# A change to a kernel

A Trainium2 kernel in raw Bass. Each change is traced through the code before it is run; then its result is given, and at the end why.

## The inputs

From the reference program:

~~~python
kernel_name = 'mk_lm_tower_d1_tok_ids512_r4_b3e938'
~~~

The reference program's inputs, by name, type and shape:

~~~text
x: int32 [32, 96]
L0_tok_emb: float32 [8000, 128]
L0_tok_Wq: float32 [128, 128]
L0_tok_bq: float32 [128]
L0_tok_Wk: float32 [128, 128]
L0_tok_bk: float32 [128]
L0_tok_Wv: float32 [128, 128]
L0_tok_bv: float32 [128]
L0_tok_attn_scale: float32 [128]
L0_tok_Wo: float32 [128, 128]
L0_tok_bo: float32 [128]
L0_tok_g1: float32 [128]
L0_tok_beta1: float32 [128]
L0_tok_W1: float32 [128, 512]
L0_tok_bf1: float32 [512]
L0_tok_W2: float32 [512, 128]
L0_tok_bf2: float32 [128]
L0_tok_g2: float32 [128]
L0_tok_beta2: float32 [128]
L0_attn_Wq: float32 [1024, 128]
L0_attn_Wk: float32 [1024, 128]
L0_attn_Wv: float32 [1024, 128]
L0_attn_Wo: float32 [128, 1024]
L0_ffn_ln1_g: float32 [128]
L0_ffn_ln1_b: float32 [128]
L0_ffn_Wr: float32 [128, 64]
L0_ffn_codebook: float32 [64, 64]
L0_ffn_W1: float32 [64, 128, 512]
L0_ffn_b1: float32 [64, 512]
L0_ffn_W2: float32 [64, 512, 128]
L0_ffn_b2: float32 [64, 128]
L0_ffn_Ws1: float32 [128, 256]
L0_ffn_bs1: float32 [256]
L0_ffn_Ws2: float32 [256, 128]
L0_ffn_bs2: float32 [128]
L0_ffn_ffln_g: float32 [128]
L0_ffn_ffln_b: float32 [128]
L0_ffn_Wf1: float32 [128, 512]
L0_ffn_bf1: float32 [512]
L0_ffn_Wf2: float32 [512, 128]
L0_ffn_bf2: float32 [128]
~~~

## The kernel

This version passes the check below. Parts that the changes do not touch are left out, as marked.

~~~python
from contextlib import ExitStack
import concourse.bass as bass
import numpy as np
from concourse import mybir
F32 = mybir.dt.float32
I32 = mybir.dt.int32
U32 = mybir.dt.uint32
ACT = mybir.ActivationFunctionType
ALU = mybir.AluOpType
AX = mybir.AxisListType
B, N, D = 32, 96, 128
G = 2
PAIRS = B // G
TN = G * N
T = B * N
VOCAB, DFF, H = 8000, 512, 8
FC = DFF // D
# ... lines 18 to 25 stand in the diff
CPB = N // CROWS
CH = G * CPB
CW = CROWS * N
DEPTH = 3
TRING = 4
POOL_CHUNKS = (1, 6, 9, 10, 13)
BIGS = 18
ACT_BIG = (0, 2, 4, 6, 8, 14, 16)
EPS_TOK, EPS = 1e-6, 1e-5
SCALE = 1.0 / float(D) ** 0.5
# ... lines 36 to 39 left out
WCOLS = 2 * DFF + FC
ROWS = ["bv", "bo", "g1", "beta1", "bf2", "g2", "beta2", "bs2", "fbf2"]
def program(nc, io, out):
    with ExitStack() as ctx:
        def sb(name, shape, dt=F32):
            return ctx.enter_context(nc.sbuf_tensor(name, shape, dt))
        def ps(name):
            return ctx.enter_context(nc.psum_tensor(name, [128, 512], F32))
        tok_dram = nc.dram_tensor("tok_dram", (TOPK * T, D), F32).ap()
        tab_dram = nc.dram_tensor("tab_dram", (TABN, 1), I32).ap()
        eo_dram = nc.dram_tensor("eo_dram", (TOPK * T, D), F32).ap()
        ident = sb("ident", [128, 128])
# ... lines 52 to 55 left out
        iota_e = sb("iota_e", [128, E])
# ... lines 57 to 60 left out
        w1 = sb("w1", [D, DFF])
        w2 = sb("w2", [D, FC, D])
        spread = sb("spread", [128, PAIRS * G * TOPK * D])
# ... lines 64 to 67 left out
        cbT = sb("cbT", [DR, E])
        ws1 = sb("ws1", [D, DSH])
        ws2 = sb("ws2", [D, SC2, D])
        wf1 = sb("wf1", [D, DFF])
        wf2 = sb("wf2", [D, FC, D])
        cols = sb("cols", [D, 7 + FC + SC2 + FC])
        bq, bk, ascale = cols[:, 0:1], cols[:, 1:2], cols[:, 2:3]
        ln1_g, ln1_b, ffln_g, ffln_b = (cols[:, i:i + 1] for i in range(3, 7))
# ... lines 76 to 105 left out
        aT = sb("aT", [D, TN])
        x1 = sb("x1", [N, G, D])
        xn = sb("xn", [N, G, D])
        xg = sb("xg", [N, G, D])
        x1n = sb("x1n", [N, G, D])
        x1b = sb("x1b", [N, G, D])
        x1T = sb("x1T", [D, TN])
        hid = sb("hid", [D, FC, TN])
        x2 = sb("x2", [N, G, D])
        h0 = sb("h0", [N, G, D])
        xa = sb("xa", [N, G, D])
        xaT = sb("xaT", [D, TN])
        gT = sb("gT", [D, H, TN])
# ... lines 119 to 125 left out
        h1 = sb("h1", [N, G, D])
        h1n = sb("h1n", [N, G, D])
        tn = sb("tn", [N, G, D])
        hT = sb("hT", [D, TN])
        rT = sb("rT", [DR, TN])
        lg = sb("lg", [N, G, E])
        top = sb("top", [N, G, 8])
        topi = sb("topi", [N, G, 8], U32)
        topf = sb("topf", [N, G * TOPK])
# ... lines 135 to 137 left out
        wnow = sb("wnow", [N, G, TOPK])
        oh = sb("oh", [N, G, TOPK, E])
        ohs = sb("ohs", [N, G, E])
        cum = sb("cum", [N, E])
        rjunk = sb("rjunk", [N, G * TOPK, E])
        rank = sb("rank", [N, G * TOPK])
        slotf = sb("slotf", [N, G * TOPK])
# ... lines 145 to 151 left out
        vr = sb("vr", [N, G])
        rstd2 = sb("rstd2", [N, G])
        cntf = sb("cntf", [MAXT, E])
        cnti = sb("cnti", [MAXT, E], I32)
        ntf = sb("ntf", [MAXT, E])
        tend = sb("tend", [MAXT, E])
        le = sb("le", [MAXT, E])
        lejunk = sb("lejunk", [MAXT, E])
# ... lines 160 to 188 stand in the diff
        p_v = b_v[0:N, 0:G * D].rearrange("p (g n) -> p g n", g=G)
        p_o = p_v
        p_xT = b_v[:, 256:256 + TN]
        p_y = b_y[0:N, 0:G * D].rearrange("p (g n) -> p g n", g=G)
        p_lg = b_y[0:N, 0:G * E]
        p_rank = b_y[0:N, 128:128 + G * E].rearrange("p (g n) -> p g n", g=G)
        s = {n: ctx.enter_context(nc.semaphore("s_" + n)) for n in [
            "early", "late", "consts", "gate", "raw_mm", "raw_ev", "pool_c", "tab_init", "ids",
            "emb", "xs", "xs_t", "xT", "qkv", "qk_ev", "v_ev", "add_v", "add_p", "tanh", "score",
            "nmax", "exp1", "p1t_ps", "p1T", "aT_ps", "aT", "y", "x1n", "x1b", "x1T_ps", "x1T",
            "big", "big_a", "big_v", "y2", "xa", "xaT_ps", "xaT", "nb2", "exp2", "rs2", "pn",
# ... lines 200 to 217 stand in the diff
                u, p = u + BIGS, p - 1
            if isinstance(p, int) and p < 0:
                return
            emptied(eng, p, u)
        def emptied(eng, p, u):
            if u in ACT_BIG:
                eng.wait_ge(s["big_a"], p * len(ACT_BIG) + ACT_BIG.index(u) + 1)
            else:
                rest = [x for x in range(BIGS) if x not in ACT_BIG]
                eng.wait_ge(s["big_v"], p * len(rest) + rest.index(u) + 1)
        def filled(eng, p, u, alone=False):
            eng.wait_ge(s["big"], p * BIGS + u + 1)
            if alone:
                eng.sem_inc(s["gate"], 1)
        def pipeline(eng, begin, chunk, post, pre, lead, loop=None):
# ... lines 233 to 236 left out
            def body(p, posts, is_last):
                for c in range(CH):
                    if lead is not None:
                        if c + lead < CH:
                            put(p, c + lead)
                        elif not is_last:
                            put(p + 1, c + lead - CH)
                    sides(p, c, posts, not is_last)
                    if lead is None:
# ... lines 246 to 261 left out
            if loop is not None:
                loop.enter(DEPTH + 1)
            with eng.Fori(DEPTH + 1, PAIRS - 1) as p:
                if loop is not None:
                    loop.at(p)
                body(p, every, False)
            if loop is not None:
# ... lines 269 to 274 left out
        def _(sp):
            def load(dst, src, sem):
                sp.dma_start(dst, src).then_inc(sem, 16)
            load(tok_i[:, :], io["x"], s["ids"])
            load(ident[:, :], io["ident"], s["early"])
# ... lines 280 to 290 left out
            load(w1[:, :], io["L0_tok_W1"], s["late"])
            load(w2[:, :, :], io["L0_tok_W2"].rearrange("(c p) n -> p c n", p=D), s["late"])
# ... lines 293 to 300 left out
            sp.wait_ge(s["pool_c"], 1)
            load(tab_dram.rearrange("(p n) a -> p (n a)", p=128), sentinel[:, :], s["tab_init"])
            def store_tokens(p):
                gate(sp, s["tn"], p + 1)
                rows = tok_dram[bass.ds(p * TN * TOPK, TN * TOPK), :]
                for k in range(TOPK):
                    sp.dma_start(rows.rearrange("(g n k) d -> n g k d", g=G, k=TOPK)[:, :, k, :],
                                 tn[:, :, :]).then_inc(s["tn_st"], 16)
            store_tokens(0)
            with sp.Fori(1, PAIRS) as p:
# ... lines 311 to 328 stand in the diff
                for r in range(RING):
                    load_tile(u, r)
            for r in range(RING):
                gate(sp, s_st[r], turns * 16)
            def load_results(p):
                rows = eo_dram[bass.ds(p * TN * TOPK, TN * TOPK), :]
                sp.dma_start(er[:, bass.ds(p, 1), :, :, :].rearrange("n a g k d -> n (a g) (k d)"),
                             rows.rearrange("(g n k) d -> n g (k d)", g=G, k=TOPK)).then_inc(s["er"], 16)
            load_results(0)
            with sp.Fori(1, PAIRS) as p:
                gate(sp, s["er"], 16 * p)
                load_results(p)
            def store_out(p):
                gate(sp, s["of"], p + 1)
                sp.dma_start(out[bass.ds(p * G, G), :, :].rearrange("g n d -> n g d"),
                             of[:, :, :]).then_inc(s["out"], 16)
            store_out(0)
            with sp.Fori(1, PAIRS) as p:
                store_out(p)
            sp.wait_ge(s["out"], 16 * PAIRS)
            sp.wait_ge(s["tn_st"], 16 * TOPK * PAIRS)
        @block.gpsimd
        def _(pool):
            pool.memset(sentinel[:, :], TOPK * T).then_inc(s["pool_c"], 1)
# ... lines 353 to 356 left out
            pool.iota(choice[:, :], [[TOPK * N, B], [1, TOPK]], base=0, channel_multiplier=TOPK)\
                .then_inc(s["pool_c"], 1)
            pool.iota(iota_e[:, :], [[1, E]], base=0, channel_multiplier=0,
# ... lines 360 to 362 left out
            for r in range(RING):
                pool.memset(hrow[r][:, :], 0.0).then_inc(s["pool_c"], 1)
            def gather_emb(p):
                if isinstance(p, int) and p == 0:
                    pool.wait_ge(s["ids"], 17)
                else:
                    gate(pool, s["xs"], p)
                pool.tensor_copy(ei_now[:, :], eidx[:, bass.ds(p * G, G)]).then_inc(s["ei"], 1)
                gate(pool, s["ei"], p + 1)
                for g in range(G):
                    pool.indirect_dma_start(
                        emb_rows[:, g, :], None, io["L0_tok_emb"],
                        bass.IndirectOffsetOnAxis(ap=ei_now[:, g:g + 1].bitcast(U32), axis=0),
                        bounds_check=VOCAB - 1, oob_is_err=False).then_inc(s["emb"], 16)
            def begin(p):
                pass
            def chunk(p, c):
# ... lines 380 to 388 left out
                pool.tensor_tensor(
                    tbuf[:, c % TRING, :].rearrange("p (a m n) -> p a m n", a=QG, m=4),
                    qv.unsqueeze(3).to_broadcast([D, QG, 4, N]),
                    kv.unsqueeze(1).unsqueeze(1).to_broadcast([D, QG, 4, N]), ALU.add).then_inc(s["add_p"], 1)
# ... lines 393 to 403 left out
            def x1_bias(p):
                pool.wait_ge(s["x1n"], p + 1)
                pool.tensor_tensor(x1b[:, :, :], x1n[:, :, :],
                                   row["bf2"][:, :].unsqueeze(1).to_broadcast([N, G, D]),
                                   ALU.add).then_inc(s["x1b"], 1)
            def normalise(k):
                def f(p):
                    pool.wait_ge(s["rs2"], 4 * p + k + 1)
                    v = pr[:, 4 * k:4 * k + 4, :]
                    pool.tensor_tensor(v, v, rs2[:, 4 * k:4 * k + 4].unsqueeze(2).to_broadcast([N, 4, N]),
                                       ALU.mult).then_inc(s["pn"], 1)
                return f
            def keep_h(p):
                gate(pool, s["hT"], p + 1)
                pool.tensor_copy(hall[:, bass.ds(p, 1), :], hT[:, :]).then_inc(s["hcopy"], 1)
            def scatter_ids(p):
                if isinstance(p, int) and p == 0:
                    pool.wait_ge(s["tab_init"], 16)
                gate(pool, s["slot"], p + 1)
                if not (isinstance(p, int) and p == 0):
                    gate(pool, s["scat"], p * 16 * G * TOPK)
                pool.tensor_copy(tid_now[:, :], choice[:, bass.ds(p * G * TOPK, G * TOPK)]).then_inc(s["tid"], 1)
                gate(pool, s["tid"], p + 1)
                scatter_batch(p, 0)
            def scatter_batch(p, g):
                for k in range(TOPK):
                    j = g * TOPK + k
                    pool.indirect_dma_start(
                        tab_dram, bass.IndirectOffsetOnAxis(ap=slot_now[:, j:j + 1].bitcast(U32), axis=0),
                        tid_now[:, j:j + 1], None, bounds_check=TABN - 1,
                        oob_is_err=False).then_inc(s["scat"], 16)
            def scatter_rest(p):
                scatter_batch(p, 1)
            pipeline(pool, begin, chunk,
                     {3: [rstd_of(0)], 4: [x1_bias], 7: [rstd_of(1)], 8: [rstd_of(2)],
                      17: [normalise(0)], 18: [normalise(1)], 19: [normalise(2)], 20: [normalise(3)],
# ... lines 440 to 479 stand in the diff
            rstd_last(0)
            with pool.Fori(1, PAIRS) as p:
                rstd_last(p)
        @block.scalar
        def _(act):
            act.preload_act_table(ACT.Exp)
            act.wait_ge(s["early"], 16 * (6 + len(ROWS)))
            def begin(p):
# ... lines 488 to 496 left out
            def xT_copy(p):
                act.wait_ge(s["xs_t"], p + 1)
                act.activation(xT[:, :], p_xT, ACT.Identity).then_inc(s["xT"], 1)
# ... lines 500 to 505 left out
            def aT_copy(p):
                act.wait_ge(s["aT_ps"], p + 1)
                act.activation(aT[:, :], b_t[:, 0:TN], ACT.Identity).then_inc(s["aT"], 1)
            def x1T_copy(p):
                act.wait_ge(s["x1T_ps"], p + 1)
                act.activation(x1T[:, :], b_t[:, 0:TN], ACT.Identity).then_inc(s["x1T"], 1)
            def relu(p):
                filled(act, p, 0)
                for c in range(2):
                    last = act.activation(hid[:, c, :], big[0][:, c * TN:(c + 1) * TN], ACT.Relu,
                                          bias=bf1[:, c:c + 1])
                last.then_inc(s["big_a"], 1)
            def xaT_copy(p):
                act.wait_ge(s["xaT_ps"], p + 1)
                act.activation(xaT[:, :], b_t[:, 0:TN], ACT.Identity).then_inc(s["xaT"], 1)
            def g_copy(k):
                def f(p):
                    filled(act, p, 2 + k)
                    act.activation(gT[:, 2 * k:2 * k + 2, :].rearrange("p a n -> p (a n)"),
                                   big[(2 + k) % 3][:, 0:2 * TN], ACT.Identity).then_inc(s["big_a"], 1)
                return f
            def vv_copy(k):
                def f(p):
                    filled(act, p, 6 + k)
                    act.activation(vv[:, k // 2, (k % 2) * 512:(k % 2 + 1) * 512],
                                   big[(6 + k) % 3][0:N, :], ACT.Identity).then_inc(s["big_a"], 1)
# ... lines 532 to 540 left out
            def prT_copy(k):
                def f(p):
                    filled(act, p, 14 + k)
                    act.activation(prT[:, 4 * k:4 * k + 4, :].rearrange("p a n -> p (a n)"),
                                   big[(14 + k) % 3][0:N, 0:4 * N], ACT.Identity).then_inc(s["big_a"], 1)
                return f
            def hT_affine(p):
                act.wait_ge(s["hT_ps"], p + 1)
                if not (isinstance(p, int) and p == 0):
                    act.wait_ge(s["hcopy"], p)
                act.activation(hT[:, :], b_t[:, 0:TN], ACT.Identity, bias=ln1_b, scale=ln1_g).then_inc(s["hT"], 1)
            def rT_copy(p):
                act.wait_ge(s["rT_ps"], p + 1)
                act.activation(rT[:, :], b_t[0:DR, 0:TN], ACT.Identity).then_inc(s["rT"], 1)
            def gate_exp(p):
                act.wait_ge(s["gap"], p + 1)
                act.activation(egap[:, :], gap[:, :], ACT.Exp, scale=1.0 / TEMP).then_inc(s["egap"], 1)
            pipeline(act, begin, chunk,
                     {0: [exp1], 2: [aT_copy], 5: [x1T_copy], 6: [relu], 10: [xaT_copy],
                      11: [g_copy(0)], 12: [g_copy(2)], 13: [vv_copy(0)], 14: [vv_copy(2)],
                      16: [exp2(0)], 17: [exp2(1)], 18: [prT_copy(0), exp2(2)], 19: [exp2(3)],
                      20: [prT_copy(2)], 27: [hT_affine], 28: [rT_copy], 30: [gate_exp]},
                     {10: [xT_copy]}, 1)
# ... lines 564 to 582 stand in the diff
                    last = act.activation(sh[:, c, :], b_t[:, c * TN:(c + 1) * TN], ACT.Silu,
                                          bias=bs1[:, c:c + 1])
                last.then_inc(s["sh"], 1)
            def silu_last(p):
                for c in range(FC):
                    if c % 2 == 0:
                        act.wait_ge(s["f1"], 2 * p + c // 2 + 1)
                    last = act.activation(fh[:, c, :], big[c // 2][:, (c % 2) * TN:(c % 2 + 1) * TN],
                                          ACT.Silu, bias=fbf1[:, c:c + 1])
# ... lines 592 to 595 left out
            with act.Fori(2, PAIRS) as p:
# ... lines 597 to 600 left out
        def _(dve):
            class Chain:
                count, base, first = 0, None, 0
                def link(self, ins):
                    self.count += 1
                    ins.then_inc(s["chain"], 1)
                def now(self):
                    return self.count if self.base is None else self.base + self.count
                def wait(self):
                    dve.wait_ge(s["chain"], self.now())
                def gate(self):
                    gate(dve, s["chain"], self.now())
                def enter(self, p):
                    self.start, self.first = self.count, p
                def at(self, p):
# ... lines 616 to 624 left out
            ch.link(dve.tensor_scalar(neg_f[:, :], tok_f[:, :], 0.0, float(VOCAB), ALU.is_lt, ALU.mult))
            ch.wait()
            ch.link(dve.tensor_tensor(tok_f[:, :], tok_f[:, :], neg_f[:, :], ALU.add))
            ch.wait()
            dve.tensor_scalar(eidx[:, :], tok_f[:, :], 0.0, float(VOCAB - 1), ALU.max, ALU.min).then_inc(s["ids"], 1)
            dve.wait_ge(s["early"], 16 * (6 + len(ROWS)))
            dve.wait_ge(s["pool_c"], 8 + RING)
            dve.tensor_scalar(bs2q[:, :], row["bs2"][:, :], SHARED, None, ALU.mult)
            dve.tensor_copy(apad[:, 31:32], ascale).then_inc(s["consts"], 1)
            def begin(p):
# ... lines 635 to 639 left out
                dve.tensor_scalar(kT[:, :], b_qk[:, TN:2 * TN], bk, None, ALU.add).then_inc(s["qk_ev"], 1)
# ... lines 641 to 643 left out
            def chunk(p, c):
# ... lines 645 to 651 left out
                dve.tensor_tensor(
                    tbuf[:, c % TRING, :].rearrange("p (a m n) -> p a m n", a=QG, m=4),
                    qv.unsqueeze(3).to_broadcast([D, QG, 4, N]),
                    kv.unsqueeze(1).unsqueeze(1).to_broadcast([D, QG, 4, N]), ALU.add).then_inc(s["add_v"], 1)
            def v_copy(p):
                dve.wait_ge(s["qkv"], p + 1)
                dve.tensor_tensor(vrow[:, :, :], p_v, row["bv"][:, :].unsqueeze(1).to_broadcast([N, G, D]),
                                  ALU.add).then_inc(s["v_ev"], 1)
# ... lines 660 to 663 left out
            def x_rows(p):
                dve.wait_ge(s["emb"], 16 * G * (p + 1))
                dve.scalar_tensor_tensor(xs[:, :, :], emb_rows[:, :, :], float(np.float32(D) ** np.float32(0.5)),
                                         pe_rows[:, :].unsqueeze(1).to_broadcast([N, G, D]),
                                         ALU.mult, ALU.add).then_inc(s["xs"], 1)
                dve.wait_ge(s["xs"], p + 1)
                dve.tensor_tensor(res[:, bass.ds(p, 1), :, :].rearrange("p a g d -> p (a g) d"), xs[:, :, :],
                                  row["bo"][:, :].unsqueeze(1).to_broadcast([N, G, D]), ALU.add).then_inc(s["res"], 1)
# ... lines 672 to 674 left out
            def p1T_copy(p):
# ... lines 676 to 678 left out
                dve.tensor_copy(p1T[:, :, :].rearrange("p g n -> p (g n)"), b_t[0:N, 0:TN]).then_inc(s["p1T"], 1)
            def ln_stats(x, eps, mv=mv, ve=ve, done="ve"):
# ... lines 681 to 688 left out
                dve.tensor_scalar(ve[:, :], mv[:, :, 1], eps, None, ALU.add).then_inc(s[done], 1)
# ... lines 690 to 712 left out
            def x1_norm(p):
                ch.link(ln_apply(p, 0, x1, xn))
                gamma_beta("g1", "beta1", x1n).then_inc(s["x1n"], 1)
# ... lines 716 to 732 left out
            def xa_norm(p):
                ln_apply(p, 2, h0, xa).then_inc(s["xa"], 1)
            def g_copy(k):
                def f(p):
                    filled(dve, p, 2 + k)
                    dve.tensor_copy(gT[:, 2 * k:2 * k + 2, :].rearrange("p a n -> p (a n)"),
                                    big[(2 + k) % 3][:, 0:2 * TN]).then_inc(s["big_v"], 1)
                return f
            def vv_copy(k):
                def f(p):
                    filled(dve, p, 6 + k)
                    dve.tensor_copy(vv[:, k // 2, (k % 2) * 512:(k % 2 + 1) * 512],
                                    big[(6 + k) % 3][0:N, :]).then_inc(s["big_v"], 1)
                return f
            def mask_max(k):
                def f(p):
# ... lines 749 to 757 left out
                    dve.tensor_scalar(nb2[:, 4 * k:4 * k + 4], mx2[:, 4 * k:4 * k + 4], -SCALE, None,
                                      ALU.mult).then_inc(s["nb2"], 1)
# ... lines 760 to 765 left out
            def prT_copy(k):
                def f(p):
                    filled(dve, p, 14 + k)
                    dve.tensor_copy(prT[:, 4 * k:4 * k + 4, :].rearrange("p a n -> p (a n)"),
                                    big[(14 + k) % 3][0:N, 0:4 * N]).then_inc(s["big_v"], 1)
# ... lines 771 to 776 left out
            def h1_norm(p):
# ... lines 778 to 786 left out
                dve.tensor_scalar(ve2[:, :], vr[:, :], EPS, None, ALU.add).then_inc(s["ve2"], 1)
                dve.tensor_tensor(res[:, bass.ds(p, 1), :, :].rearrange("p a g d -> p (a g) d"),
                                  h1[:, :, :], h1n[:, :, :], ALU.add).then_inc(s["res"], 1)
            def tn_rows(p):
                dve.wait_ge(s["rstd2"], 2 * p + 2)
                if not (isinstance(p, int) and p == 0):
                    dve.wait_ge(s["tn_st"], 16 * TOPK * p)
# ... lines 794 to 808 left out
            def one_hot(p):
# ... lines 810 to 819 left out
                dve.tensor_tensor(ohs[:, :, :], oh[:, :, 0, :], oh[:, :, 1, :], ALU.add).then_inc(s["oh"], 1)
            def gate_weights(p):
# ... lines 822 to 828 left out
                dve.tensor_scalar(wts[:, bass.ds(p, 1), :].rearrange("p a j -> p (a j)"),
                                  wnow[:, :, :].rearrange("p g k -> p (g k)"), 1.0, None,
                                  ALU.mult).then_inc(s["res"], 1)
            def ranks(p):
# ... lines 833 to 839 left out
                ch.link(dve.tensor_tensor(cum[:, :], cum[:, :], ohs[:, 0, :], ALU.add))
                ch.wait()
                ch.link(dve.tensor_tensor(cum[:, :], cum[:, :], ohs[:, 1, :], ALU.add))
                ch.wait()
                ch.link(dve.scalar_tensor_tensor(slotf[:, :], topf[:, :], float(T), rank[:, :], ALU.mult, ALU.add))
                ch.wait()
                if not (isinstance(p, int) and p == 0):
                    dve.wait_ge(s["scat"], p * 16 * G * TOPK)
                dve.tensor_scalar(slot_now[:, :], slotf[:, :], 1.0, None, ALU.mult).then_inc(s["slot"], 1)
            def products():
                for i in range(4):
                    dve.wait_ge(s["raw_mm"], i + 1)
                    bank = [big[0], big[1], big[2], b_t][i]
                    dst = (mh if i < 2 else vo)[:, (i % 2) * 512:(i % 2 + 1) * 512]
                    dve.tensor_copy(dst, bank[:, :]).then_inc(s["raw_ev"], 1)
            def pre_or_products(p):
                x_rows(p)
                if isinstance(p, int) and p == 1:
# ... lines 858 to 868 left out
            ch.link(dve.tensor_scalar(cnti[:, :], b_t[0:MAXT, 0:E], float(TILE - 1), None, ALU.add))
            ch.wait()
            ch.link(dve.tensor_scalar(cnti[:, :], cnti[:, :], TILE.bit_length() - 1, None, ALU.logical_shift_right))
# ... lines 872 to 875 left out
            ch.link(dve.tensor_tensor_scan(tend[:, :], cntf[:, :], ntf[:, :], 0.0, ALU.mult, ALU.add))
            ch.wait()
            ch.link(dve.tensor_scalar(le[:, :], tend[:, :], iota_t[0:MAXT, 0:1], None, ALU.is_le))
            ch.wait()
            ch.link(dve.tensor_reduce(tcol[:, 0:1], le[:, :], AX.X, ALU.add))
            ch.link(dve.tensor_tensor_reduce(lejunk[:, :], le[:, :], ntf[:, :], 1.0, 0.0, ALU.mult, ALU.add,
                                             tcol[:, 1:2]))
            ch.wait()
            ch.link(dve.tensor_scalar(tinfo[:, 0:1], tcol[:, 0:1], float(E - 1), None, ALU.min))
# ... lines 885 to 895 stand in the diff
                                             ALU.mult, ALU.add))
            ch.wait()
# ... lines 898 to 938 stand in the diff
                                           None, ALU.mult))
                dve.wait_ge(s["er"], 16 * (p + 1))
                ch2.wait()
                for g in range(G):
                    last = dve.scalar_tensor_tensor(hm1[:, g, :], er[:, bass.ds(p, 1), g, 0, :].rearrange("p a d -> p (a d)"), wl[:, 2 * g:2 * g + 1],
                                                    bs2q[:, :], ALU.mult, ALU.add)
                ch2.link(last)
                ch2.wait()
                for g in range(G):
                    last = dve.scalar_tensor_tensor(hm2[:, g, :], er[:, bass.ds(p, 1), g, 1, :].rearrange("p a d -> p (a d)"), wl[:, 2 * g + 1:2 * g + 2],
                                                    hm1[:, g, :], ALU.mult, ALU.add)
# ... lines 950 to 952 left out
                ch2.link(dve.scalar_tensor_tensor(hm[:, :, :], p_y, SHARED, hm2[:, :, :], ALU.mult, ALU.add))
                ch2.wait()
                for g in range(G):
                    last = dve.bn_stats(stat[:, g, :], hm[:, g, :])
                ch2.link(last)
                ch2.gate()
# ... lines 959 to 962 left out
                dve.tensor_scalar(ve[:, :], mv[:, :, 1], EPS, None, ALU.add).then_inc(s["fve"], 1)
                ch2.link(dve.tensor_tensor(rh2[:, :, :], hm[:, :, :],
                                           res[:, bass.ds(p, 1), :, :].rearrange("p a g d -> p (a g) d"), ALU.add))
                dve.wait_ge(s["frstd"], p + 1)
                for g in range(G):
                    last = dve.tensor_scalar(fn[:, g, :], hm[:, g, :], mv[:, g, 0:1], rstd[:, g:g + 1],
                                             ALU.subtract, ALU.mult)
                last.then_inc(s["fn"], 1)
            def f_affine(p):
                dve.wait_ge(s["fT_ps"], p + 1)
                dve.tensor_scalar(fT[:, :], b_v[:, 0:TN], ffln_g, ffln_b, ALU.mult, ALU.add).then_inc(s["fT"], 1)
            def keep_rh(p):
                if not (isinstance(p, int) and p == 0):
                    dve.wait_ge(s["of"], p)
                ch2.wait()
                ch2.link(dve.tensor_tensor(rh[:, :, :], rh2[:, :, :],
                                           row["fbf2"][:, :].unsqueeze(1).to_broadcast([N, G, D]), ALU.add))
            def output(p):
                dve.wait_ge(s["f2"], p + 1)
                ch2.wait()
                if not (isinstance(p, int) and p == 0):
                    dve.wait_ge(s["out"], 16 * p)
                dve.tensor_tensor(of[:, :, :], b_s[0:N, 0:G * D].rearrange("p (g n) -> p g n", g=G),
                                  rh[:, :, :], ALU.add).then_inc(s["of"], 1)
            class Chain2(Chain):
                def at(self, p):
# ... lines 989 to 1016 left out
        def _(pe):
# ... lines 1018 to 1077 left out
            def project1(p):
                pe.wait_ge(s["aT"], p + 1)
# ... lines 1080 to 1084 left out
            def x1_turn(p):
                pe.wait_ge(s["x1n"], p + 1)
# ... lines 1087 to 1089 left out
            def ffn1(p):
                pe.wait_ge(s["x1T"], p + 1)
                for c in range(FC):
# ... lines 1093 to 1096 left out
                    if c % 2:
                        last.then_inc(s["big"], 1)
# ... lines 1099 to 1111 left out
            def heads_g(k):
                def f(p):
# ... lines 1114 to 1119 left out
                    last.then_inc(s["big"], 1)
                return f
            def heads_v(k):
                def f(p):
                    big_freed(pe, p, 6 + k)
                    g = k // 2
                    pe.matmul(big[(6 + k) % 3][0:N, :], xaT[:, g * N:(g + 1) * N],
                              vo[:, (k % 2) * 512:(k % 2 + 1) * 512], start=True, stop=True).then_inc(s["big"], 1)
                return f
            def scores(k):
                def f(p):
# ... lines 1131 to 1138 left out
                    last.then_inc(s["big"], 1)
                return f
            def pr_turn(k):
                def f(p):
# ... lines 1143 to 1147 left out
                    last.then_inc(s["big"], 1)
                return f
            def attend2(k):
                def f(p):
                    if k == 0:
                        pe.wait_ge(s["v_ev"], min(p + 3, PAIRS) if isinstance(p, int) else p + 3)
# ... lines 1154 to 1161 left out
            def tn_turn(p):
                pe.wait_ge(s["tn"], p + 1)
                pe.wait_ge(s["xaT"], min(p + 2, PAIRS) if isinstance(p, int) else p + 2)
                for g in range(G):
                    last = pe.transpose(b_t[:, g * N:(g + 1) * N], tn[:, g, :], ident[0:N, 0:N])
                last.then_inc(s["hT_ps"], 1)
            def router(p):
                pe.wait_ge(s["hT"], p + 1)
                pe.matmul(b_t[0:DR, 0:TN], wr[:, :], hT[:, :], start=True, stop=True).then_inc(s["rT_ps"], 1)
            def logits(p):
                pe.wait_ge(s["rT"], p + 1)
                pe.wait_ge(s["ve"], 3 * min(p + 1, PAIRS - 1) + 2 if isinstance(p, int) else 3 * p + 5)
                for g in range(G):
                    last = pe.matmul(p_lg[:, g * E:(g + 1) * E], rT[:, g * N:(g + 1) * N], cbT[:, :],
# ... lines 1176 to 1185 left out
            def pre_turn(p):
                xs_turn(p)
                if isinstance(p, int) and p == 1:
                    products()
            pipeline(pe, begin, chunk,
                     {1: [p1_turn], 2: [attend1], 3: [project1], 5: [x1_turn], 6: [ffn1], 7: [ffn2],
                      10: [xa_turn], 11: [heads_g(0), heads_g(1)], 12: [heads_g(2), heads_g(3)],
                      13: [heads_v(0), heads_v(1)], 14: [heads_v(2), heads_v(3)], 15: [scores(0)],
                      16: [scores(1)], 17: [scores(2)], 18: [scores(3), pr_turn(0)],
                      19: [pr_turn(1), attend2(0)], 20: [pr_turn(2), attend2(1)],
                      21: [pr_turn(3), attend2(2)], 22: [attend2(3)], 27: [tn_turn], 28: [router],
                      29: [logits], 31: [ranks]},
                     {10: [pre_turn], 11: [qkv]}, None)
# ... lines 1199 to 1211 stand in the diff
                t = u * RING + r
                if not (isinstance(t, int) and t == 0):
                    pe.wait_ge(s["hbT"], t)
                pe.wait_ge(s_h[r], 16 * (u + 1))
                pe.transpose(b_t[:, 0:TILE], hrow[r][:, :], ident[:, :]).then_inc(s["tr"], 1)
            def expert1(u, r):
                t = u * RING + r
# ... lines 1219 to 1268 stand in the diff
                for c in range(SC2):
                    last = pe.matmul(b_t[:, c * TN:(c + 1) * TN], ws1[:, c * D:(c + 1) * D],
                                     hall[:, bass.ds(p, 1), :].rearrange("p a n -> p (a n)"),
                                     start=True, stop=True)
                last.then_inc(s["sh_ps"], 1)
            def shared2(p):
                pe.wait_ge(s["sh"], p + 1)
                if not (isinstance(p, int) and p == 0):
# ... lines 1277 to 1282 left out
            def f_turn(p):
                pe.wait_ge(s["fn"], p + 1)
                for g in range(G):
                    last = pe.transpose(b_v[:, g * N:(g + 1) * N], fn[:, g, :], ident[0:N, 0:N])
                last.then_inc(s["fT_ps"], 1)
            def last1(p):
                pe.wait_ge(s["fT"], p + 1)
                if not (isinstance(p, int) and p == 0):
                    pe.wait_ge(s["fa"], p)
                for c in range(FC):
                    last = pe.matmul(big[c // 2][:, (c % 2) * TN:(c % 2 + 1) * TN], wf1[:, c * D:(c + 1) * D],
                                     fT[:, :], start=True, stop=True)
                    if c % 2:
                        last.then_inc(s["f1"], 1)
            def last2(p):
                pe.wait_ge(s["fa"], p + 1)
                if not (isinstance(p, int) and p == 0):
                    pe.wait_ge(s["of"], p)
                for g in range(G):
                    for c in range(FC):
                        last = pe.matmul(b_s[0:N, g * D:(g + 1) * D], fh[:, c, g * N:(g + 1) * N], wf2[:, c, :],
                                         start=(c == 0), stop=(c == FC - 1))
                last.then_inc(s["f2"], 1)
            pe.wait_ge(s["eo"], turns * RING)
            pe.sem_inc(s["gate"], 1)
# ... lines 1308 to 1321 left out
def _inputs(inputs):
# ... lines 1323 to 1339 left out
    w1 = f["L0_ffn_W1"]
    w2 = f["L0_ffn_W2"].reshape(E, FC, D, D).transpose(0, 2, 1, 3).reshape(E, D, DFF)
# ... lines 1342 to 1364 left out
~~~

## The check

Each version is built for the chip and then run in the instruction-level simulator with its race detector on. The run must end, and the outputs must be finite and agree with the reference within bounds. A version can fail by a data race, a semaphore race, a deadlock, NaN or inf, wrong values, a read of memory that it has not written, or a refusal by the build. The simulator fills memory that was never written with NaN and refuses most reads of bytes that still belong to an earlier tile. The race detector takes semaphore waits and drains, with what follows from them, as order. Queue order serves between TensorE's matmuls and transposes, except in the row-tile case below; on another engine it does not order a compute instruction's write after an earlier compute instruction's read, whatever the distance. It also counts as data races, when nothing orders them, two engines on one PSUM bank and 32-partition quadrant, reads included; two matmuls from different row tiles of one tiling mode into one bank and quadrant; and two Pool instructions in which different Q7 cores both read or both write the same 16 partitions, the cores being counted from each operand's start partition. A wait on an engine's compute instruction covers its earlier compute instructions. Most reads of SBUF or PSUM bytes last written under another tensor's name are refused, padding included.

## Change 1, to the kernel above

~~~diff
--- before.py
+++ after.py
@@ -18,8 +18,8 @@
 E, DR, TOPK, DSH = 64, 64, 2, 256
 SC2 = DSH // D
 TILE = 128
-RING = 3
-MAXT = (T * TOPK - E) // TILE + E + 1
+RING = 4
+MAXT = -(-((T * TOPK - E) // TILE + E) // RING) * RING
 TABN = E * T
 QG = N // 32
 CROWS = 12
@@ -160,29 +160,25 @@
         tcol = sb("tcol", [MAXT, 8])
         ui = sb("ui", [MAXT, 1], I32)
         uii = sb("uii", [MAXT, 1], I32)
-        tinfo = sb("tinfo", [MAXT, 5])
-        ttab = sb("ttab", [1, 2 * MAXT + 3], I32)
+        tinfo = sb("tinfo", [MAXT, 4])
+        ttab = sb("ttab", [1, MAXT + 3], I32)
+        trow = sb("trow", [MAXT, 1], I32)
+        idrows = sb("idrows", [MAXT, TILE], I32)
+        idf = sb("idf", [MAXT, TILE])
         wbuf = sb("wbuf", [D, RING, WCOLS])
         b2buf = sb("b2buf", [1, RING, D])
         iall = sb("iall", [TILE, MAXT], I32)
         igather = sb("igather", [TILE, RING], I32)
         iscatter = sb("iscatter", [TILE, RING], I32)
         hrow = [sb(f"hrow{r}", [TILE, D]) for r in range(RING)]
-        hbT = sb("hbT", [D, RING, TILE])
-        act_h = sb("act_h", [D, RING, DFF])
+        hbT = sb("hbT", [D, 2, TILE])
+        act_h = sb("act_h", [D, 2, DFF])
         eo = [sb(f"eo{r}", [TILE, D]) for r in range(RING)]
         er = spread[0:N, :].rearrange("p (a g k d) -> p a g k d", a=PAIRS, g=G, k=TOPK)
         wl = sb("wl", [N, G * TOPK])
         sh = sb("sh", [D, SC2, TN])
-        hm1 = sb("hm1", [N, G, D])
-        hm2 = sb("hm2", [N, G, D])
-        hm = sb("hm", [N, G, D])
-        rh = sb("rh", [N, G, D])
-        rh2 = sb("rh2", [N, G, D])
-        fn = sb("fn", [N, G, D])
-        fT = sb("fT", [D, TN])
-        fh = sb("fh", [D, FC, TN])
         of = sb("of", [N, G, D])
+        hm1, hm2, hm, rh, rh2, fn, fT, fh = x1, x2, h1, x1n, xg, xn, aT, hid
         b_s, b_qk, b_v, b_t, b_y = ps("b_s"), ps("b_qk"), ps("b_v"), ps("b_t"), ps("b_y")
         big = [ps("big0"), ps("big1"), ps("big2")]
         p_score = b_s[0:N, 0:TN].rearrange("p (g n) -> p g n", g=G)
@@ -200,18 +196,20 @@
             "o", "tn", "tn_st", "hT_ps", "hT", "hcopy", "rT_ps", "rT", "lg", "gap", "egap", "oh",
             "rank_ps", "rank", "slot", "tid", "ei", "scat", "ve", "rstd", "ve2", "rstd2", "chain", "res",
             "cnt", "tinfo", "trow", "ttab",
-            "w0", "w1", "w2", "i0", "i1", "i2", "h0", "h1", "h2", "st0", "st1", "st2",
+            "idrows", "idf", "ids_t", "iall", "cg", "cs",
+            *[f"{n}{r}" for n in ("w", "h", "st") for r in range(RING)],
             "tr", "hbT", "g1", "silu", "g2", "eo",
             "er", "copied", "sh_ps", "sh", "ys", "hm", "rh", "fve", "frstd", "fn", "fT_ps", "fT", "f1",
             "fa", "f2", "of", "out"]}
-        s_w, s_i, s_h, s_st = [s["w0"], s["w1"], s["w2"]], [s["i0"], s["i1"], s["i2"]], [s["h0"], s["h1"], s["h2"]], [s["st0"], s["st1"], s["st2"]]
+        s_w, s_h, s_st = ([s[f"{n}{r}"] for r in range(RING)] for n in ("w", "h", "st"))
         block = ctx.enter_context(nc.Block())
         def gate(eng, sem, value):
             eng.wait_ge(sem, value)
             eng.sem_inc(s["gate"], 1)
         def turns_less(eng, n):
-            at = 2 * MAXT + n
-            return eng.value_load(ttab[0:1, at:at + 1], min_val=RING - n, max_val=MAXT // RING - n)
+            at = MAXT + n
+            return eng.value_load(ttab[0:1, at:at + 1], min_val=T * TOPK // TILE // RING - n,
+                                  max_val=MAXT // RING - n)
         def big_freed(eng, p, u):
             u = u - 3
             if u < 0:
@@ -311,18 +309,13 @@
                 store_tokens(p)
             sp.wait_ge(s["ttab"], 1)
             turns = turns_less(sp, 0)
-            sp.wait_ge(s["scat"], 16 * TOPK * B)
             def load_tile(u, r, again=True):
                 t = u * RING + r
                 if again:
                     gate(sp, s["g2"], t - RING + 1)
                 e = sp.value_load(ttab[0:1, bass.ds(t, 1)], min_val=0, max_val=E - 1)
-                off = sp.value_load(ttab[0:1, bass.ds(MAXT + t, 1)], min_val=0, max_val=TABN - TILE)
                 sp.dma_start(wbuf[:, r, :], io["wpack"][bass.ds(e, 1), :, :]).then_inc(s_w[r], 16)
                 sp.dma_start(b2buf[0:1, r, :], io["L0_ffn_b2"][bass.ds(e, 1), :]).then_inc(s_w[r], 16)
-                if again:
-                    gate(sp, s_h[r], u * 16)
-                sp.dma_start(iall[:, bass.ds(t, 1)], tab_dram[bass.ds(off, TILE), :]).then_inc(s_i[r], 16)
             for r in range(RING):
                 load_tile(0, r, again=False)
             with sp.Fori(1, turns) as u:
@@ -440,40 +433,53 @@
                       24: [rstd2_of(0)], 25: [rstd2_of(1)], 28: [keep_h], 37: [scatter_ids],
                       44: [scatter_rest]},
                      {6: [gather_emb]}, 3)
+            pool.wait_ge(s["scat"], 16 * TOPK * B)
+            pool.wait_ge(s["tinfo"], 1)
+            pool.indirect_dma_start(
+                idrows[:, :], None, tab_dram.rearrange("(a b) n -> a (b n)", b=TILE),
+                bass.IndirectOffsetOnAxis(ap=trow[:, :].bitcast(U32), axis=0),
+                bounds_check=TABN // TILE - 1, oob_is_err=False).then_inc(s["idrows"], 16)
             pool.wait_ge(s["ttab"], 1)
             turns = turns_less(pool, 0)
             pool.wait_ge(s["tn_st"], 16 * TOPK * PAIRS)
             def gather_tile(u, r, again=True):
                 t = u * RING + r
-                gate(pool, s_i[r], (u + 1) * 16)
+                gate(pool, s["cg"], t + 1)
                 if again:
                     gate(pool, s["tr"], t - RING + 1)
-                pool.tensor_copy(igather[:, r:r + 1], iall[:, bass.ds(t, 1)]).then_inc(s["copied"], 1)
-                if again:
-                    gate(pool, s["copied"], 2 * t - RING + 1)
-                else:
-                    pool.wait_ge(s["copied"], t + 1)
                 pool.indirect_dma_start(
                     hrow[r][:, :], None, tok_dram,
                     bass.IndirectOffsetOnAxis(ap=igather[:, r:r + 1].bitcast(U32), axis=0),
                     bounds_check=TOPK * T - 1, oob_is_err=False).then_inc(s_h[r], 16)
-            def scatter_tile(u, r, after):
+            def scatter_tile(u, r):
                 t = u * RING + r
+                gate(pool, s["cs"], t + 1)
                 gate(pool, s["eo"], t + 1)
-                pool.tensor_copy(iscatter[:, r:r + 1], iall[:, bass.ds(t, 1)]).then_inc(s["copied"], 1)
-                gate(pool, s["copied"], after + 1)
                 pool.indirect_dma_start(
                     eo_dram, bass.IndirectOffsetOnAxis(ap=iscatter[:, r:r + 1].bitcast(U32), axis=0),
                     eo[r][:, :], None, bounds_check=TOPK * T - 1, oob_is_err=False).then_inc(s_st[r], 16)
             for r in range(RING):
                 gather_tile(0, r, again=False)
-            with pool.Fori(1, turns) as u:
-                for r in range(RING):
-                    gather_tile(u, r)
-                    scatter_tile(u - 1, r, 2 * (u * RING + r) - RING + 1)
-            last = turns_less(pool, 1)
+            gather_tile(1, 0)
+            gather_tile(1, 1)
+            gather_tile(1, 2)
+            scatter_tile(0, 0)
+            gather_tile(1, 3)
+            scatter_tile(0, 1)
+            with pool.Fori(2, turns) as u:
+                gather_tile(u, 0)
+                scatter_tile(u - 2, 2)
+                gather_tile(u, 1)
+                scatter_tile(u - 2, 3)
+                gather_tile(u, 2)
+                scatter_tile(u - 1, 0)
+                gather_tile(u, 3)
+                scatter_tile(u - 1, 1)
+            before, last = turns_less(pool, 2), turns_less(pool, 1)
+            scatter_tile(before, 2)
+            scatter_tile(before, 3)
             for r in range(RING):
-                scatter_tile(last, r, 2 * RING * last + RING + r)
+                scatter_tile(last, r)
             def rstd_last(p):
                 pool.wait_ge(s["fve"], p + 1)
                 pool.tensor_tensor(rstd[:, :], ve[:, :], neghalf[:, :], ALU.pow).then_inc(s["frstd"], 1)
@@ -564,19 +570,44 @@
             act.preload_act_table(ACT.Silu)
             act.wait_ge(s["ttab"], 1)
             turns = turns_less(act, 0)
-            def silu(u, r):
+            def silu(u, r, after=True):
                 t = u * RING + r
                 act.wait_ge(s["g1"], t + 1)
                 for c in range(FC):
-                    last = act.activation(act_h[:, r, c * TILE:(c + 1) * TILE],
-                                          big[r][:, c * TILE:(c + 1) * TILE], ACT.Silu,
+                    last = act.activation(act_h[:, r % 2, c * TILE:(c + 1) * TILE],
+                                          big[r % 2][:, c * TILE:(c + 1) * TILE], ACT.Silu,
                                           bias=wbuf[:, r, 2 * DFF + c:2 * DFF + c + 1])
                 last.then_inc(s["silu"], 1)
+            def gather_index(u, r):
+                if not isinstance(u, int):
+                    gate(act, s_h[r], 16 * u)
+                elif u > 0:
+                    act.wait_ge(s_h[r], 16 * u)
+                act.activation(igather[:, r:r + 1], iall[:, bass.ds(u * RING + r, 1)], ACT.Identity)\
+                    .then_inc(s["cg"], 1)
+            def scatter_index(u, r):
+                if not isinstance(u, int):
+                    gate(act, s_st[r], 16 * u)
+                elif u > 0:
+                    act.wait_ge(s_st[r], 16 * u)
+                act.activation(iscatter[:, r:r + 1], iall[:, bass.ds(u * RING + r, 1)], ACT.Identity)\
+                    .then_inc(s["cs"], 1)
+            act.wait_ge(s["iall"], 1)
             for r in range(RING):
+                gather_index(0, r)
+            for r in range(RING):
+                gather_index(1, r)
+                scatter_index(0, r)
                 silu(0, r)
-            with act.Fori(1, turns) as u:
+            with act.Fori(1, turns - 1) as u:
                 for r in range(RING):
+                    gather_index(u + 1, r)
+                    scatter_index(u, r)
                     silu(u, r)
+            last = turns_less(act, 1)
+            for r in range(RING):
+                scatter_index(last, r)
+                silu(last, r)
             def silu_shared(p):
                 act.wait_ge(s["sh_ps"], p + 1)
                 for c in range(SC2):
@@ -885,11 +916,10 @@
             ch.link(dve.tensor_tensor(tcol[:, 2:3], iota_t[0:MAXT, 0:1], tcol[:, 1:2], ALU.subtract))
             ch.link(dve.tensor_scalar(ui[:, :], tend[:, E - 1:E], float(RING - 1), 1.0 / RING, ALU.add, ALU.mult))
             ch.wait()
-            ch.link(dve.tensor_scalar(tcol[:, 3:4], tcol[:, 2:3], float(TILE), None, ALU.mult))
+            ch.link(dve.scalar_tensor_tensor(tcol[:, 3:4], tinfo[:, 0:1], float(T // TILE), tcol[:, 2:3],
+                                             ALU.mult, ALU.add))
             ch.wait()
-            ch.link(dve.scalar_tensor_tensor(tcol[:, 4:5], tinfo[:, 0:1], float(T), tcol[:, 3:4], ALU.mult, ALU.add))
-            ch.wait()
-            dve.tensor_scalar(tinfo[:, 1:2], tcol[:, 4:5], float(TABN - TILE), None, ALU.min)
+            dve.tensor_scalar(trow[:, :], tcol[:, 3:4], float(TABN // TILE - 1), None, ALU.min)
             ch.link(dve.tensor_copy(tcol[:, 5:6], ui[:, :]))
             ch.wait()
             ch.link(dve.scalar_tensor_tensor(tcol[:, 6:7], tcol[:, 5:6], float(-RING), tend[:, E - 1:E],
@@ -898,41 +928,40 @@
             ch.link(dve.tensor_scalar(tcol[:, 7:8], tcol[:, 6:7], float(-RING), None, ALU.is_le))
             ch.wait()
             for n in range(3):
-                last = dve.tensor_scalar(tinfo[:, 2 + n:3 + n], tcol[:, 5:6], tcol[:, 7:8], float(n),
+                last = dve.tensor_scalar(tinfo[:, 1 + n:2 + n], tcol[:, 5:6], tcol[:, 7:8], float(n),
                                          ALU.subtract, ALU.subtract)
             last.then_inc(s["tinfo"], 1)
             dve.wait_ge(s["trow"], 1)
-            dve.tensor_copy(ttab[0:1, :], b_y[0:1, 0:2 * MAXT + 3]).then_inc(s["ttab"], 1)
+            dve.tensor_copy(ttab[0:1, :], b_y[0:1, 0:MAXT + 3]).then_inc(s["ttab"], 1)
             dve.wait_ge(s["ttab"], 1)
             turns = turns_less(dve, 0)
+            dve.wait_ge(s["idrows"], 16)
+            dve.tensor_copy(idf[:, :], idrows[:, :]).then_inc(s["idf"], 1)
+            dve.wait_ge(s["ids_t"], 1)
+            dve.tensor_copy(iall[:, :], b_v[:, 0:MAXT]).then_inc(s["iall"], 1)
             def hb_affine(u, r):
                 t = u * RING + r
                 dve.wait_ge(s["tr"], t + 1)
-                dve.tensor_scalar(hbT[:, r, :], b_t[:, 0:TILE], ln1_g, ln1_b, ALU.mult, ALU.add).then_inc(s["hbT"], 1)
-            def eo_copy(u, r, again=True):
+                dve.tensor_scalar(hbT[:, r % 2, :], b_t[:, 0:TILE], ln1_g, ln1_b, ALU.mult, ALU.add)\
+                    .then_inc(s["hbT"], 1)
+            def eo_copy(u, r):
                 t = u * RING + r
                 dve.wait_ge(s["g2"], t + 1)
-                if again:
+                if not (isinstance(u, int) and u == 0):
                     dve.wait_ge(s_st[r], 16 * u)
-                dve.tensor_copy(eo[r][:, :], [b_s, b_qk, b_v][r][:, 0:D]).then_inc(s["eo"], 1)
-            hb_affine(0, 0)
-            hb_affine(0, 1)
-            hb_affine(0, 2)
-            eo_copy(0, 0, again=False)
-            hb_affine(1, 0)
-            eo_copy(0, 1, again=False)
-            hb_affine(1, 1)
-            eo_copy(0, 2, again=False)
-            hb_affine(1, 2)
-            eo_copy(1, 0)
+                dve.tensor_copy(eo[r][:, :], [b_s, b_qk][r % 2][:, 0:D]).then_inc(s["eo"], 1)
+            def turn(u, before):
+                for r in range(RING):
+                    hb_affine(u, r)
+                    if r >= 2:
+                        eo_copy(u, r - 2)
+                    elif before is not None:
+                        eo_copy(before, r + 2)
+            turn(0, None)
+            turn(1, 0)
             with dve.Fori(2, turns) as u:
-                hb_affine(u, 0)
-                eo_copy(u - 1, 1)
-                hb_affine(u, 1)
-                eo_copy(u - 1, 2)
-                hb_affine(u, 2)
-                eo_copy(u, 0)
-            for r in (1, 2):
+                turn(u, u - 1)
+            for r in (2, 3):
                 eo_copy(turns_less(dve, 1), r)
             def mixture(p):
                 ch2.link(dve.tensor_scalar(wl[:, :], wts[:, bass.ds(p, 1), :].rearrange("p a j -> p (a j)"), 1.0,
@@ -1199,13 +1228,13 @@
             pe.wait_ge(s["slot"], PAIRS)
             pe.matmul(b_t[0:MAXT, 0:E], ones[:, 0:MAXT], cum[:, :], start=True, stop=True).then_inc(s["cnt"], 1)
             pe.wait_ge(s["tinfo"], 1)
-            for i in range(2):
-                pe.matmul(b_y[0:1, i * MAXT:(i + 1) * MAXT], tinfo[:, i:i + 1], ident[0:MAXT, 0:MAXT],
-                          start=True, stop=True)
+            pe.matmul(b_y[0:1, 0:MAXT], tinfo[:, 0:1], ident[0:MAXT, 0:MAXT], start=True, stop=True)
             for i in range(3):
-                last = pe.matmul(b_y[0:1, 2 * MAXT + i:2 * MAXT + i + 1], tinfo[:, 2 + i:3 + i],
+                last = pe.matmul(b_y[0:1, MAXT + i:MAXT + i + 1], tinfo[:, 1 + i:2 + i],
                                  ident[0:MAXT, 0:1], start=True, stop=True)
             last.then_inc(s["trow"], 1)
+            pe.wait_ge(s["idf"], 1)
+            pe.transpose(b_v[:, 0:MAXT], idf[:, :], ident[0:MAXT, 0:MAXT]).then_inc(s["ids_t"], 1)
             pe.wait_ge(s["ttab"], 1)
             turns = turns_less(pe, 0)
             def tile_turn(u, r):
@@ -1219,50 +1248,40 @@
                 pe.wait_ge(s["hbT"], t + 1)
                 pe.wait_ge(s_w[r], 32 * (u + 1))
                 for c in range(FC):
-                    last = pe.matmul(big[r][:, c * TILE:(c + 1) * TILE], wbuf[:, r, c * D:(c + 1) * D],
-                                     hbT[:, r, :], start=True, stop=True)
+                    last = pe.matmul(big[r % 2][:, c * TILE:(c + 1) * TILE], wbuf[:, r, c * D:(c + 1) * D],
+                                     hbT[:, r % 2, :], start=True, stop=True)
                 last.then_inc(s["g1"], 1)
-            def expert2(u, r, before=None):
+            def expert2(u, r, before):
                 t = u * RING + r
                 pe.wait_ge(s["silu"], t + 1)
-                if before is not None:
-                    pe.wait_ge(s["eo"], before * RING + r + 1)
-                elif not isinstance(u, int):
-                    pe.wait_ge(s["eo"], t - RING + 1)
-                o = [b_s, b_qk, b_v][r][:, 0:D]
+                if r:
+                    if not (isinstance(t, int) and t < 2):
+                        pe.wait_ge(s["eo"], t - 1)
+                elif before is not None:
+                    pe.wait_ge(s["eo"], before * RING + RING - 1)
+                o = [b_s, b_qk][r % 2][:, 0:D]
                 for c in range(FC):
-                    pe.matmul(o, act_h[:, r, c * TILE:(c + 1) * TILE], wbuf[:, r, DFF + c * D:DFF + (c + 1) * D],
-                              start=(c == 0), stop=False)
+                    pe.matmul(o, act_h[:, r % 2, c * TILE:(c + 1) * TILE],
+                              wbuf[:, r, DFF + c * D:DFF + (c + 1) * D], start=(c == 0), stop=False)
                 pe.matmul(o, ones[0:1, 0:TILE], b2buf[0:1, r, :], start=False, stop=True).then_inc(s["g2"], 1)
+            def turn(u, before, after):
+                for r in range(RING):
+                    expert1(u, r)
+                    if r < RING - 1:
+                        tile_turn(u, r + 1)
+                    elif after is not None:
+                        tile_turn(after, 0)
+                    if r:
+                        expert2(u, r - 1, before)
+                    elif before is not None:
+                        expert2(before, RING - 1, None)
             tile_turn(0, 0)
-            expert1(0, 0)
-            tile_turn(0, 1)
-            expert1(0, 1)
-            tile_turn(0, 2)
-            expert2(0, 0)
-            expert1(0, 2)
-            tile_turn(1, 0)
-            expert2(0, 1)
+            turn(0, None, 1)
             with pe.Fori(1, turns - 1) as u:
-                expert1(u, 0)
-                tile_turn(u, 1)
-                expert2(u - 1, 2)
-                expert1(u, 1)
-                tile_turn(u, 2)
-                expert2(u, 0)
-                expert1(u, 2)
-                tile_turn(u + 1, 0)
-                expert2(u, 1)
-            u, before = turns_less(pe, 1), turns_less(pe, 2)
-            expert1(u, 0)
-            tile_turn(u, 1)
-            expert2(before, 2)
-            expert1(u, 1)
-            tile_turn(u, 2)
-            expert2(u, 0, before)
-            expert1(u, 2)
-            expert2(u, 1, before)
-            expert2(u, 2, before)
+                turn(u, u - 1, u + 1)
+            last, before = turns_less(pe, 1), turns_less(pe, 2)
+            turn(last, before, None)
+            expert2(last, RING - 1, before)
             def shared1(p):
                 if not (isinstance(p, int) and p == 0):
                     pe.wait_ge(s["sh"], p)
~~~

### Trace

1. Hunks in order.
- RING 3→4, MAXT formula.
- `tinfo`, `ttab` shrink; `trow`, `idrows`, `idf` added; `hbT`, `act_h` become two slots; eight last-phase buffers become aliases of `x1, x2, h1, x1n, xg, xn, aT, hid`.
- Semaphores: `i*` removed; `idrows, idf, ids_t, iall, cg, cs` and a fourth `w/h/st` added; `turns_less` offset and minimum.
- SP: the per-tile index load and its waits go.
- Pool: one gather of table rows into `idrows`; gathers and scatters reordered.
- ACT: index copies into `igather`, `iscatter`; two-bank `silu`.
- DVE: `trow`, `idf`, `iall`; new eo order.
- PE: smaller table matmuls, a transpose into `b_v`, two-bank experts.

2. Sizes. T*TOPK = 6144; (6144-64)//128 = 47, +64 = 111, rounded up to fours: MAXT = 112, as before. At most 111 tiles exist, so turns ≤ 28 = MAXT//4; at least 48 tiles, so turns ≥ 12, the minimum in `turns_less`. Does `ui` round safely? For tend = 4k the value k+0.75 may become k+1; then tend-4(k+1) = -4 triggers `is_le` -RING and one is subtracted. For 4k+3 a tie rounding up gives -5, also corrected. Closed.

3. SBUF growth per partition: wbuf +4112, b2buf, hrow, eo +512 each, idrows and idf +512 each; hbT -512, act_h -2048; aliases remove 6*1024 + 768 + 3072 = 9984. The net is a decrease.

4. Table row. `tcol[:, 3:4]` = e*24 + index within the expert; T/TILE = 24, and a tab_dram row of 128 entries is exactly a tile. Inputs `tinfo[:, 0:1]` and `tcol[:, 2:3]` are linked and precede a `ch.wait()`. `trow` carries no increment: can the Pool DMA read it early? It waits `tinfo` ≥ 1, raised by a later DVE instruction; a wait covers earlier ones. The clip at 1535 keeps every index in bounds, so all 112 rows of `idrows` are written. Padding tiles have e = 63 and t-total, as the old offset had; such a duplicate writes the same values.

5. Does the row gather see all scatters? Each pair issues 4 scatters of 16; 16 pairs give 1024 = `16 * TOPK * B`. Closed. DVE waits `idrows` ≥ 16, converts to fp32 (ids ≤ 6144, exact), and PE waits `idf` before `pe.transpose(b_v[:, 0:MAXT], idf[:, :], ident[0:MAXT, 0:MAXT])`: [112,128] to [128,112], 448 bytes of one bank. The Trainium skill's PSUM page gives fp32 output for an fp32 transpose. `iall` is read after `ids_t`. Cycle? Pool needs `tinfo`; DVE then needs PE's `trow`, then `idrows`; PE needs `idf` only after issuing `trow`. None. Earlier `b_v` readers on DVE precede `idf`; ACT's `p_xT` read belongs to the finished tower. Later `f_turn` waits `fn`, after the `iall` copy.

6. ttab has 115 columns: 112 experts plus three counts from tinfo columns 1..3. PE writes columns 0..114 of b_y, DVE copies 115. `turns_less` reads 112+n. Agrees.

7. PE order by tile t: expert1(t), turn(t+1), expert2(t-1).
- Prologue: turn 0, E1 0, turn 1, E1 1, turn 2, E2 0, E1 2, turn 3, E2 1, E1 3, turn 4, E2 2.
- Trip u=1: E1 4, turn 5, E2 3, E1 5, turn 6, E2 4, and so on.
- Last: expert1(last,3), no turn, expert2(last,2), then expert2(last,3). Every tile appears once.

8. Two-slot reuse. Does expert1(t) overwrite `big[t%2]` before silu(t-2) reads it? Expert2(t-2), earlier on PE, waited `silu` ≥ t-1. Does hb_affine(t) overwrite hbT read by expert1(t-2)? It waits `tr` ≥ t+1, and that transpose follows expert1(t-1) on PE. Does silu(t) overwrite act_h read by expert2(t-2)? `g1` ≥ t+1 follows expert2(t-2). Output banks: expert2(t) waits `eo` ≥ t-1, so tile t-2 has been copied; for r=0 the formula before*4+3 at t=4 gives 3 = t-1. For t=0,1 no copy is outstanding. `b_t` is protected by `hbT` ≥ t. No bank has two engines at once.

9. wbuf. `gate(sp, s["g2"], t - RING + 1)` makes tile t-4 finished, silu's bias read included since expert2 waits for it. Two loads give 32 per use, matching `32 * (u + 1)`.

10. Pool order: gathers 0..6, scatter 0, gather 7, scatter 1, then gather t followed by scatter t-6 (u=2: gather 8, scatter 2, gather 9, scatter 3, gather 10, scatter 4, gather 11, scatter 5). After the last trip remain (turns-2; 2,3) and (turns-1; 0..3), exactly the tail. Gathers wait `cg` ≥ t+1 and `tr` ≥ t-3: hrow has been read.

11. ACT order: gather indices 0..3, then per t: gather index t+4, scatter index t, silu t. `cg` and `cs` thus count in tile order. The loop ends at turns-2 and writes gather index up to turns-1; the tail lacks only scatter and silu. The largest column is 27*4+3 = 111. igather reuse waits s_h ≥ 16u (gather u-1 landed); iscatter waits s_st ≥ 16u. Can a later DMA meet those waits? Gather u is issued only after `cg` from that wait, scatter u after `cs`; PE's 16(u+1) wait precedes the transpose that releases gather u+1. One DMA on each of `s_h[r]` and `s_st[r]` is in flight, in keeping with the Trainium skill's DMA page: one semaphore per in-flight slot.

12. Is an int32 Identity on ACT exact? The skill's ScalarE page gives fp32 compute; 6144 is exact, and Pool issues its DMAs after ACT's semaphore. The skill does not name int32 for ACTIVATE, so some doubt stays with the build.

13. Deadlock. ACT step t waits gather t and scatter t-4. Scatter t-4 follows gather t+2, which needs cg t+3 (ACT step t-2) and transpose t-2. It needs eo of tile t-4, whose DVE predecessor is hb_affine(t-2), and g2 of t-4, whose predecessors are turn(t-2) and expert1(t-3); none needs ACT beyond silu(t-4). DVE's eo_copy(t-2) waits scatter t-6, behind gather t, which hb_affine(t) already required. PE's turn(t+1) needs gather t+1, behind scatter t-6. Every edge goes to earlier work. DVE eo order is 0,1 in turn 0; 2,3,4,5 in turn 1; tail 2,3 of the last: complete.

14. Aliases. Shapes match each use: [N,G,D], [D,TN], [D,FC,TN]. Pool's last read of `x1n` and PE's of `xn`-derived data, `aT` and `hid` lie in the finished tower; DVE has since waited `trow`, `idrows` and `g2`. ACT writes `hid` as fh only after PE's `f1`. All eight names stay distinct in the last phase, and names of the tensors are unchanged by a Python alias, so no foreign-name read arises. The left-out Chain lines cannot be checked.

15. Hrow memsets: DVE waits `8 + RING`, and `tinfo` carries that to Pool before gather 0. Last phase: PE waits `eo` for all tiles and SP waits every s_st at turns*16 before reading eo_dram.

16. No fault was found. The riskiest new access is ACT rewriting igather and iscatter under DMAs, closed by `gate(act, s_h[r], 16 * u)` and `gate(act, s_st[r], 16 * u)`. Remaining doubt is the int32 activation and unseen lines. The forecast is a pass.

Verdict before the run: it passes the check (chance of passing: 82 in 100).

### Result

The version failed with a data race.

~~~text
RaceCondition: Single-core race (core 0)
WRITE(eo_dram) without proper synchronization with prior op WRITE(eo_dram) that updates s_st0 to 336, but this WRITE only waited on s_st0 >= 320. Both are SDMA packets (numbered per (queue, engine) ring, over the whole run, in the order their producers registered them): prior is packet #261 on SWDGE queue 0 (qPoolDynamic) engine 0; current is packet #262 on SWDGE queue 0 (qPoolDynamic) engine 0: same ring (engine 0), but no packet from #261 up to (not including) #262 carries DMB or WB, and a bit on the later packet itself orders nothing before it. Remedy: DMB or WB on the earlier packet (or on [cut]
Prior Instruction I-1078 :  PL DMACopy out=[dt.float32@eo_dram_set:[[128, 6144], [1, 128]]] in=[dt.float32@eo0_set:[[128, 128], [1, 128]], dt.uint32@iscatter_set:[[4, 128], [1, 1]], R[Pool_val_6143_1076]] queue=qPoolDynamic mode=Copy oob_is_err=False cce_op=AluOpType.bypass single_packet=False ant_dge_precooked=False  update:S[s_st0]+=16
Current Instruction I-1087 :  PL DMACopy out=[dt.float32@eo_dram_set:[[128, 6144], [1, 128]]] in=[dt.float32@eo1_set:[[128, 128], [1, 128]], dt.uint32@iscatter_set+1:[[4, 128], [1, 1]], R[Pool_val_6143_1085]] queue=qPoolDynamic mode=Copy oob_is_err=False cce_op=AluOpType.bypass single_packet=False ant_dge_precooked=False  update:S[s_st1]+=16
~~~

## Trying a fix

Two scatters write common rows of `eo_dram`. The prior one brings `s_st0` to 336 = 16*21, so it is `scatter_tile(last, 0)`, tile 80; the current one, on `eo1`, is tile 81. Its order reaches only `s_st0` >= 320, through `scatter_index`. Real tiles hold distinct ids, so tile 81 is padding and the total is 81. There `le` is 1 for all 64 experts; the clip gives expert 63, and `tcol[:, 2:3]` is 81-81 = 0: the row of tile 80. Step 4 excused such duplicates, but equal values are no order. `RING = 4` set it off: 81 fills threes exactly, fours leave 81 to 83. The remedy text is cut. Padding must carry only the sentinel 6144; doing this in `idf` keeps scatters unserialised and holds for any expert counts.

~~~diff
--- before.py
+++ after.py
@@ -915,4 +915,5 @@
             ch.link(dve.tensor_scalar(tinfo[:, 0:1], tcol[:, 0:1], float(E - 1), None, ALU.min))
             ch.link(dve.tensor_tensor(tcol[:, 2:3], iota_t[0:MAXT, 0:1], tcol[:, 1:2], ALU.subtract))
+            dve.tensor_scalar(tcol[:, 4:5], tcol[:, 0:1], float(E - 1), float(TOPK * T), ALU.subtract, ALU.mult)
             ch.link(dve.tensor_scalar(ui[:, :], tend[:, E - 1:E], float(RING - 1), 1.0 / RING, ALU.add, ALU.mult))
             ch.wait()
@@ -937,5 +938,5 @@
             turns = turns_less(dve, 0)
             dve.wait_ge(s["idrows"], 16)
-            dve.tensor_copy(idf[:, :], idrows[:, :]).then_inc(s["idf"], 1)
+            dve.tensor_scalar(idf[:, :], idrows[:, :], tcol[:, 4:5], None, ALU.max).then_inc(s["idf"], 1)
             dve.wait_ge(s["ids_t"], 1)
             dve.tensor_copy(iall[:, :], b_v[:, 0:MAXT]).then_inc(s["iall"], 1)
~~~

Column 4 of `tcol`, free since the change, is at most 0 for a real tile and 6144 for padding, so `max` keeps real ids and turns padding ids into the sentinel, which `bounds_check` drops. The wait on `ttab` orders the column before its read; no count or space changes. Scatters that drop every row must still raise their semaphores, as tiles 82 and 83 already required. The aliased last phase, which the failure may have hidden, is the main remaining risk. Chance of passing: 80 in 100.

The patched version passed the check.

The run confirms that padding tiles carrying only the sentinel end the race, and that no second fault lay behind it in the check; nothing was run on a chip. The patch cures the fault: padding tiles no longer write the rows they copied, for any expert counts by the code, and no wait between scatters is added. The lines that fill `iota_t` and `ntf` are left out; that they hold the tile index and each expert's tile count is read from their use. It gives up only a plain copy for one added column operation and a `max`. Padding tiles still load expert 63's weights, which is harmless.

## Why change 1 failed

The rule, from the Trainium skill's DMA page, is that neither a shared engine nor a shared queue orders a later DMA's write after an earlier one's; a completion wait does. Before the change arithmetic protected these lines, not a wait: by the printed lines, a count leaving padding could have exposed the old scatters too. Both writes carry the same result, so by the code a chip's bytes would not differ (not run).

The trace in hindsight. Step 4 reached the spot and let it go. It assumed that equal values excuse two unordered writes, although the check counts a data race by order. Its "as the old offset had" leaned on the old kernel without asking how many padding tiles `RING = 3` leaves against four.

Step 10 listed the tail `scatter_tile(last, r)` for completeness only. Steps 11 and 16 closed the waits for reuse of the same slot, `gate(act, s_st[r], 16 * u)`. No step asked what orders slot r against slot r − 1.

Taking total = 4k + 1 with one tile for expert 63 would have shown it: the real tile is in slot 0, its copy in slot 1. The test's counts are not printed, so the code alone gave a possible race, not a certain one.

The int32 doubt of step 12 was not what failed; the patched version still has those copies.

To carry over. When a change alters how a tile count is rounded up, list what the padding tiles write, and check that they write nothing or that a completion wait separates each such scatter from the real tile it repeats; equal values do not make two DMAs ordered.
